# A change to a kernel

A Trainium2 kernel in Tile. Each change is traced through the code before it is run; then its result is given, and at the end why.

## The inputs

From the reference program:

~~~python
kernel_name = 'mk_flamingo_gated_d1_seqx_r4_ec1fc5'
~~~

The reference program's inputs, by name, type and shape:

~~~text
x: float32 [32, 256, 256]
ctx_1024: float32 [32, 77, 256]
g_xattn: float32 [1]
g_ffn: float32 [1]
L0_xattn_ln_g: float32 [256]
L0_xattn_ln_b: float32 [256]
L0_xattn_w_in: float32 [1024, 256]
L0_xattn_wp_w1: float32 [128, 256]
L0_xattn_wp_b1: float32 [128]
L0_xattn_wp_ln_g: float32 [128]
L0_xattn_wp_ln_b: float32 [128]
L0_xattn_wp_w2: float32 [3, 128]
L0_xattn_wp_b2: float32 [3]
L0_xattn_w_out: float32 [256, 1024]
L0_xattn_b_out: float32 [256]
L0_ffn_Wq: float32 [256, 256]
L0_ffn_Wk: float32 [256, 256]
L0_ffn_Wv: float32 [256, 256]
L0_ffn_Wo: float32 [256, 256]
L0_ffn_Wff: float32 [256, 256]
~~~

## The kernel

This version passes the check below. Parts that the changes do not touch are left out, as marked.

~~~python
from contextlib import ExitStack
import concourse.bass as bass
import concourse.tile as tile
from concourse import mybir
from concourse.masks import make_identity
from concourse._compat import with_exitstack
F32 = mybir.dt.float32
AF = mybir.ActivationFunctionType
ALU = mybir.AluOpType
AX = mybir.AxisListType
PSUM = bass.MemoryType.PSUM
P = 128
H = 8
HF = 16
EPS = 1e-5
TINY = 1e-24
class InOrder:
    def __init__(self, tc, engine):
        self._tc, self._engine = tc, engine
    def __getattr__(self, name):
        method = getattr(self._engine, name)
        return lambda *args, **kw: self._tc.keep_in_program_order(method(*args, **kw))
# ... lines 23 to 47 left out
):
    nc = tc.nc
    B, S, D = x.shape
    M = cx.shape[1]
    NT = S // P
    NTOK = B * S
    NCTX = B * M
    GB = 4
    HD = H * P
    const = ctx.enter_context(tc.tile_pool(name="const", bufs=1))
    pa = ctx.enter_context(tc.tile_pool(name="pa", bufs=2))
    sw = ctx.enter_context(tc.tile_pool(name="sw", bufs=1))
    dram = ctx.enter_context(tc.tile_pool(name="dram", bufs=2, space=bass.MemoryType.DRAM))
    ps = ctx.enter_context(tc.tile_pool(name="ps", bufs=3, space=PSUM))
    ps_s = ctx.enter_context(tc.tile_pool(name="ps_s", bufs=2, space=PSUM))
    ps_z = ctx.enter_context(tc.tile_pool(name="ps_z", bufs=1, space=PSUM))
# ... lines 64 to 69 left out
    ident = const.tile([P, P], F32, name="ident")
    make_identity(nc, ident)
    ones = const.tile([P, P], F32, name="ones")
    dve.memset(ones, 1.0)
    nhalf = const.tile([P, 16], F32, name="nhalf")
    dve.memset(nhalf, -0.5)
    nquart = const.tile([P, H], F32, name="nquart")
    dve.memset(nquart, -0.25)
    phalf = const.tile([H, 1], F32, name="phalf")
    dve.memset(phalf, 0.5)
    gcol = const.tile([P, 2], F32, name="gcol")
    bcol = const.tile([P, 2], F32, name="bcol")
# ... lines 82 to 84 left out
    gates = const.tile([P, 2], F32, name="gates")
    act.dma_start(out=gates[:, 0:1], in_=g_xattn.partition_broadcast(P))
    act.dma_start(out=gates[:, 1:2], in_=g_ffn.partition_broadcast(P))
    winT = const.tile([P, 2, HD], F32, name="winT")
    woutT = const.tile([P, H, D], F32, name="woutT")
    ffw = {}
    for name in ("q", "k", "v"):
        ffw[name] = const.tile([P, 2, D], F32, name=f"w_{name}")
    w_of = const.tile([P, 2, 2 * D], F32, name="w_of")
    kT_all = const.tile([P, 2, NCTX], F32, name="kT_all")
    mv_x = const.tile([P, B * NT, 2], F32, name="mv_x")
    rstd_x = const.tile([P, B * NT], F32, name="rstd_x")
    nmr_x = const.tile([P, B * NT], F32, name="nmr_x")
    aw = const.tile([P, 2, H], F32, name="aw")
    tg = const.tile([P, 2], F32, name="tg")
    def rsqrt_of(r, v):
        rows, n = v.shape
        pool.tensor_tensor(r, v, nhalf[0:rows, 0:n], ALU.pow)
    def rsqrt(src, v, n, tag, rows=P, least=None):
        r = src.tile([rows, n], F32, tag=tag, name=tag)
        if least is None:
            pool.tensor_scalar(r, v, EPS, None, ALU.add)
        else:
            pool.tensor_scalar(r, v, least, None, ALU.max)
        rsqrt_of(r, r)
        return r
    def mm_tile():
        return ps.tile([P, 512], F32, tag="mm", name="mm")
    def head_stats(src, rows, n, tag):
        st = pa.tile([rows, n, 6], F32, tag=f"{tag}st", name=f"{tag}st")
        for i in range(n):
            dve.bn_stats(st[:, i, :], src(i))
        t = pa.tile([rows, 4, n], F32, tag=f"{tag}t", name=f"{tag}t")
        s, d, m2, n2 = (t[:, i, :] for i in range(4))
        dve.tensor_tensor(s, st[:, :, 1], st[:, :, 4], ALU.add)
        dve.tensor_tensor(d, st[:, :, 1], st[:, :, 4], ALU.subtract)
        dve.tensor_tensor(m2, st[:, :, 2], st[:, :, 5], ALU.add)
        dve.scalar_tensor_tensor(d, d, P / 4.0, d, ALU.mult, ALU.mult)
        dve.scalar_tensor_tensor(s, s, P / 4.0, s, ALU.mult, ALU.mult)
        dve.tensor_tensor(m2, m2, d, ALU.add)
        dve.tensor_tensor(n2, m2, s, ALU.add)
        dve.tensor_scalar(d, m2, P - 1.0, None, ALU.add)
        dve.reciprocal(d, d)
        return m2, n2, d
    def transpose_in(src):
        pt = mm_tile()
        for t in range(NT):
            for c in range(2):
                pe.transpose(
                    pt[:, c * S + t * P : c * S + (t + 1) * P],
                    src[:, t, c * P : (c + 1) * P],
                    ident,
                )
        return pt
    fvx = []
    nrx = const.tile([P, 4, 2 * H], F32, name="nrx")
    kept = [{} for _ in range(B)]
    given = set()
    def run(b, stage, *which):
        key = (b, stage.__name__, which)
        if key not in given:
            given.add(key)
            stage(b, *which)
    def load_x(b):
        xt = pa.tile([P, NT, D], F32, tag="x", name="x", bufs=8)
        nc.sync.dma_start(out=xt, in_=x_v[:, b])
        return xt
    def load_queries(b):
        kept[b]["x"] = load_x(b)
    def norm_inputs(b):
        xn = sw.tile([P, NT, D], F32, tag="wf_n", name="xn")
        for t in range(NT):
            i = b * NT + t
            pool.tensor_scalar(
                xn[:, t, :], kept[b]["x"][:, t, :], mv_x[:, i, 0:1], rstd_x[:, i : i + 1],
                ALU.subtract, ALU.mult,
            )
        kept[b]["xn"] = xn
    def transpose_inputs(b):
# ... lines 164 to 168 left out
        k["xq"] = pa.tile([P, 4, NT, 2, 32], F32, tag="xq", name="xq", bufs=1)
        xb = pa.tile([P, 4, NT * 2, 32], F32, tag="xb", name="xb", bufs=1)
# ... lines 171 to 174 left out
        xd = dram.tile([P, 4, NT * 2 * 32], F32, tag="xd", name="xd")
# ... lines 176 to 181 left out
    def gain_inputs(b):
        k = kept[b]
        if "xq" not in k:
            return
        xT = pa.tile([P, 2, S], F32, tag="xTc", name="xTc", bufs=1)
        k["xTc"] = xT
        xq = k.pop("xq")
        for c in range(2):
            if b < 3:
                engine, out, src = dve, xT[:, c, :], xq[:, c, :]
            else:
                engine = pool
                out = xT[:, c, :].rearrange("p (t i a) -> p i t a", t=NT, a=32)
                src = xq[:, :, :, c, :]
            engine.tensor_scalar(
                out, src, gcol[:, c : c + 1], bcol[:, c : c + 1], ALU.mult, ALU.add
            )
    def halves_due(b):
        def least(b):
            return 2 * ((min(b, B - 1) * M + M - 1) // P + 1)
        return max(least(b), (least(b) + least(b + 1) + 1) // 2) if b >= 0 else 0
    def key_features(b):
        for half in range(halves_due(b - 1), halves_due(b)):
            i, hh = half // 2, half % 2
            rows = min(P, NCTX - i * P)
            if not fvx:
                for tag in ("wA", "wB"):
                    t = sw.tile([P, 2, HD], F32, tag=tag, name="fvx")
# ... lines 210 to 212 left out
            for c in range(2):
                pe.matmul(
                    pf[0:rows, :], lhsT=kT_all[:, c, i * P : i * P + rows],
                    rhs=winT[:, c, hh * 512 : (hh + 1) * 512],
                    start=(c == 0), stop=(c == 1),
                )
            act.copy(fv[:, hh * 512 : (hh + 1) * 512], pf[0:rows, :])
    def measure_keys(b):
        for i in range(halves_due(b - 1) // 2, halves_due(b) // 2):
            rows = min(P, NCTX - i * P)
            fv = fvx[i % 4][0:rows]
            nr = nrx[0:rows, i % 4, :]
            m2, n2, rt = head_stats(lambda h: fv[:, h * P : (h + 1) * P], rows, H, "k")
            pool.tensor_tensor(nr[:, 0:H], n2, nquart[0:rows], ALU.pow)
            dve.scalar_tensor_tensor(nr[:, H : 2 * H], m2, P - 1.0, rt, ALU.min, ALU.mult)
    def align_keys(b):
        k = kept[b]
        k["fv"] = sw.tile([P, 4, D], F32, tag="ct", name="fv", bufs=2).rearrange(
            "p a d -> p (a d)"
        )[0:M]
        k["nr"] = pa.tile([M, 2 * H], F32, tag="nr", name="nr")
        at = 0
# ... lines 235 to 240 left out
    MA = 64
    MR = M - MA
    SL = MA + 32
    def weigh_keys(b):
        k = kept[b]
        k["dk"] = pa.tile([M, H // 2, 2, SL], F32, tag="dk", name="dk", bufs=1)
        pool.tensor_tensor(k["nr"], k["nr"], aw[0:M].rearrange("p w h -> p (w h)"), ALU.mult)
# ... lines 248 to 261 left out
    def transpose_keys(b, hh):
        k = kept[b]
        if hh == 0:
            k["fvT"] = pa.tile([P, H, SL], F32, tag="fvT", name="fvT", bufs=2)
        pt = mm_tile()
        for i in range(4):
            h = hh * 4 + i
            pe.matmul(
                pt[:, i * SL : (i + 1) * SL], lhsT=k["fv"][:, h * P : (h + 1) * P],
                rhs=k["dk"][:, h // 2, h % 2, :], start=True, stop=True,
            )
        out = k["fvT"][:, hh * 4 : hh * 4 + 4, :].rearrange("p h m -> p (h m)")
        (act.copy if hh == 0 else dve.tensor_copy)(out, pt[:, 0 : 4 * SL])
    def paired(pt, k, pair, rhs):
        for c in range(2):
            for i in range(2):
                h = 4 * pair + 2 * c + i
                pe.matmul(
                    pt[MA * i : MA * (i + 1), c * S : (c + 1) * S],
                    lhsT=k["fvT"][:, h, 0:MA], rhs=rhs(h), start=True, stop=True,
                )
    def key_outputs(b, pair):
        k = kept[b]
        if "vw" not in k:
            k["vw"] = pa.tile([P, 5, D], F32, tag="vw", name="vw", bufs=2)
        pg = mm_tile()
        if pair < 2:
            paired(pg, k, pair, lambda h: woutT[:, h, :])
            out = k["vw"][:, 2 * pair : 2 * pair + 2, :].rearrange("p g c -> p (g c)")
            (act.copy if pair == 0 else dve.tensor_copy)(out, pg)
            return
        for i in (1, 0):
            for j in range(4):
                n = 32 if i else MR + 1
                pe.matmul(
                    pg[32 * j : 32 * j + n, 0:D], lhsT=k["fvT"][:, 2 * j + i, MA : MA + n],
# ... lines 298 to 300 left out
    def query_ratios(b):
        k = kept[b]
        k["s"] = pa.tile([P, 5, S], F32, tag="s", name="s", bufs=1)
        k["pr"] = mm_tile()
        for t in range(NT):
            pe.matmul(
                k["pr"][:, t * P : (t + 1) * P], lhsT=qrps[b % 2][t].rearrange("p h w -> p (h w)"),
                rhs=ident, start=(t == 0), stop=False,
            )
    def query_scores(b, pair):
        k = kept[b]
        if pair < 2:
            pg = mm_tile()
            paired(pg, k, pair, lambda h: k["fqT"][:, :, h, :])
            out = k["s"][:, 2 * pair : 2 * pair + 2, :].rearrange("p g q -> p (g q)")
            (act.copy if pair == 0 else dve.tensor_copy)(out, pg)
            return
        pg = k.pop("pr")
        for i in range(2):
            for j in range(4):
# ... lines 321 to 324 left out
                )
        act.copy(k["s"][:, 4, :], pg[:, 0:S])
    def query_features(b, t, hh):
        k = kept[b]
        if hh == 0:
            k["fq", t] = pa.tile([P, HD], F32, tag="fq", name="fq", bufs=2)
        fq = k["fq", t]
        pf = mm_tile()
        for c in range(2):
            pe.matmul(
                pf, lhsT=k["xTc"][:, c, t * P : (t + 1) * P],
                rhs=winT[:, c, hh * 512 : (hh + 1) * 512],
                start=(c == 0), stop=(c == 1),
            )
        if hh == 0:
            act.copy(fq[:, 0:512], pf)
        else:
            dve.tensor_copy(fq[:, 512:1024], pf)
    def scale_queries(b, t):
# ... lines 344 to 346 left out
        rq = pa.tile([P, H], F32, tag="rq", name="rq")
# ... lines 348 to 355 left out
    def turn_queries(b, t):
        k = kept[b]
        if t == 0:
            k["fqT"] = pa.tile([P, S // 32, H, 32], F32, tag="fqT", name="fqT", bufs=1)
        if b < 2:
            for hh in range(2):
                pt = mm_tile()
                for i in range(4):
                    h = hh * 4 + i
                    pe.transpose(
                        pt[:, i * P : (i + 1) * P], k["fq", t][:, h * P : (h + 1) * P], ident
                    )
                (act.copy if hh == 0 else dve.tensor_copy)(
                    k["fqT"][:, 4 * t : 4 * t + 4, hh * 4 : hh * 4 + 4, :],
                    pt.rearrange("p (h i a) -> p i h a", h=4, a=32),
                )
            return
        fb = pa.tile([P, 4, H, 32], F32, tag="fb", name="fb", bufs=2)
# ... lines 374 to 377 left out
        fd = dram.tile([P, 4, H * 32], F32, tag="fd", name="fd")
        nc.sync.dma_start(out=fd, in_=fb.rearrange("p j h a -> p j (h a)"))
        k["fd", t] = fd
    def fetch_queries(b, t):
        k = kept[b]
        if ("fd", t) not in k:
            return
        fd = k.pop(("fd", t))
        for j in range(4):
            nc.sync.dma_start(
                out=k["fqT"][32 * j : 32 * j + 32, 4 * t : 4 * t + 4].rearrange(
                    "p i h a -> p i (h a)"
                ),
                in_=fd[:, j].rearrange("(i p) n -> p i n", p=32),
            )
    def attend(b, t):
        k = kept[b]
        po = mm_tile()
        for c in range(5):
            pe.matmul(
                po[:, 0:D], lhsT=k["s"][:, c, t * P : (t + 1) * P], rhs=k["vw"][:, c, :],
                start=(c == 0), stop=(c == 4),
            )
        dve.scalar_tensor_tensor(
            k["x"][:, t, :], po[:, 0:D], tg[:, 0:1], k["x"][:, t, :], ALU.mult, ALU.add
        )
    def ff_stats(b, t):
        k = kept[b]
        st = pa.tile([P, 6], F32, tag="st2", name="st2", bufs=4)
        mv = pa.tile([P, 2], F32, tag="mv2", name="mv2", bufs=4)
        dve.bn_stats(st, k["x"][:, t, :])
        dve.bn_aggr(mv, st)
        k["mv", t] = mv
        k["rs", t] = rsqrt(pa, mv[:, 1:2], 1, "rs2")
    def ff_norm(b, t):
        k = kept[b]
        if t == 0:
            k["xf"] = pa.tile([P, NT, D], F32, tag="xf", name="xf", bufs=1)
        dve.tensor_scalar(
            k["xf"][:, t, :], k["x"][:, t, :], k["mv", t][:, 0:1], k["rs", t][:, 0:1],
            ALU.subtract, ALU.mult,
        )
    def ff_transpose(b):
        k = kept[b]
        pt = transpose_in(k["xf"])
        xT = pa.tile([P, 2, S], F32, tag="xT", name="xT", bufs=1)
        act.copy(xT.rearrange("p c s -> p (c s)"), pt)
        k["xT"] = xT
    def ff_project(b, which):
        k = kept[b]
        xT = k["xT"]
        pp = mm_tile()
        for co in range(2):
            for c in range(2):
                pe.matmul(
                    pp[:, co * S : (co + 1) * S],
                    lhsT=ffw[which][:, c, co * P : (co + 1) * P],
                    rhs=xT[:, c, :],
                    start=(c == 0),
                    stop=(c == 1),
                )
        if which == "k":
            kT = pa.tile([P, 2, S], F32, tag="kTf", name="kTf", bufs=1)
            act.copy(kT.rearrange("p c s -> p (c s)"), pp)
            k["kTf"] = kT
        else:
            q2 = pa.tile([P, 2, 2, S], F32, tag="q2", name="q2", bufs=1)
            for i in range(2):
                act.mul(q2[:, i].rearrange("p c s -> p (c s)"), pp, par16[:, i : i + 1])
            k["q2"] = q2
    def ff_values(b):
        k = kept[b]
        pp = mm_tile()
        for t in range(NT):
            for c in range(2):
                pe.matmul(
                    pp[:, t * D : (t + 1) * D], lhsT=k["xT"][:, c, t * P : (t + 1) * P],
                    rhs=ffw["v"][:, c, :], start=(c == 0), stop=(c == 1),
                )
        v = pa.tile([P, NT, D], F32, tag="v", name="v", bufs=1)
        act.copy(v.rearrange("p t d -> p (t d)"), pp)
        k["v"] = v
    def scores(b, u):
        k = kept[b]
        g, kt = u // 2, u % 2
        sc = [ps_s.tile([P, 2, 2, S], F32, tag="sc", name="sc") for _ in range(2)]
        for j in range(4):
            rows = slice(32 * j, 32 * j + 32)
            pe.matmul(
                sc[j // 2][:, j % 2, :, :],
                lhsT=k["kTf"][rows, g, kt * P : (kt + 1) * P],
                rhs=k["q2"][rows, :, g, :],
                start=True,
                stop=True,
            )
        for jp in range(2):
            nm = pa.tile([P, 2, 2], F32, tag="nm", name="nm", bufs=4)
            dve.tensor_reduce(nm, sc[jp], AX.X, ALU.max, negate=True)
            k["sc", u, jp] = sc[jp], nm
        k["sums", u] = pa.tile([P, 4, 2], F32, tag="sums", name="sums")
    def exponents(b, u, jp):
        k = kept[b]
        sc, nm = k.pop(("sc", u, jp))
        e = pa.tile([P, 2, 2, S], F32, tag="e", name="e", bufs=5)
        for j in range(2):
            for i in range(2):
                act.activation(
                    e[:, j, i, :], sc[:, j, i, :], AF.Exp, bias=nm[:, j, i : i + 1],
                    accum_out=k["sums", u][:, 2 * jp + j, i : i + 1],
                )
        k["e", u, jp] = e
    def scale_values(b, u):
        k = kept[b]
        g, kt = u // 2, u % 2
        sums = k.pop(("sums", u))
        dve.reciprocal(sums, sums)
        dve.tensor_tensor(
            vzs[u % 2][:, :, 0:4:3, :],
            k["v"][:, kt, g * P : (g + 1) * P].rearrange("p (j i d) -> p j i d", i=2, d=16),
            sums.unsqueeze(3).to_broadcast([P, 4, 2, 16]),
            ALU.mult,
        )
    def mix_values(b, u):
        k = kept[b]
        g, kt = u // 2, u % 2
        if u == 0:
            k["zp"] = ps_z.tile([P, 2, S], F32, tag="zp", name="zp")
        es = [k.pop(("e", u, jp)) for jp in range(2)]
        for i in range(2):
            for j in range(4):
                pe.matmul(
                    k["zp"][32 * j : 32 * j + 32, g, :],
                    lhsT=vzs[u % 2][:, j, 2 * i : 2 * i + 2, :].rearrange("p i d -> p (i d)"),
                    rhs=es[j // 2][:, j % 2, i, :],
                    start=(i == 0 and kt == 0),
                    stop=(i == 1 and kt == NT - 1),
                )
        if b == B - 1 and u % 2:
            if u == 1:
                k["zT"] = pa.tile([P, 2, S], F32, tag="zT", name="zT", bufs=1)
            dve.tensor_copy(k["zT"][:, g, :], k["zp"][:, g, :])
        elif u == 3:
            zT = pa.tile([P, 2, S], F32, tag="zT", name="zT", bufs=1)
            dve.tensor_copy(zT, k.pop("zp"))
            k["zT"] = zT
    def ff_out(b, t):
        k = kept[b]
        pu = mm_tile()
        for c in range(2):
            pe.matmul(
                pu, lhsT=k["zT"][:, c, t * P : (t + 1) * P], rhs=w_of[:, c, :],
                start=(c == 0), stop=(c == 1),
            )
        if t == 0:
            k["nn"] = pa.tile([P, 2, NT], F32, tag="nn", name="nn")
            k["u"] = pa.tile([P, NT, D], F32, tag="u", name="u")
        ge = pa.tile([P, D], F32, tag="ge", name="ge")
        act.activation(
            ge, pu[:, 0:D], AF.Square, accum_out=k["nn"][:, 0, t : t + 1]
        )
        dve.tensor_copy(k["u"][:, t, :], pu[:, D : 2 * D])
    def ff_norm_first(b):
        k = kept[b]
        k["i1"] = rsqrt(pa, k["nn"][:, 0, :], NT, "i1", least=TINY)
        for t in range(NT):
            ge = pa.tile([P, D], F32, tag="ge", name="ge")
            act.activation(
                ge, k["u"][:, t, :], AF.Square, scale=k["i1"][:, t : t + 1],
                accum_out=k["nn"][:, 1, t : t + 1],
            )
    def ff_norm_second(b):
        k = kept[b]
        i2 = rsqrt(pa, k["nn"][:, 1, :], NT, "i2", least=TINY)
        pool.tensor_tensor(i2, i2, k["i1"], ALU.mult)
        k["i2"] = i2
    def ff_gelu(b):
        k = kept[b]
        u, i2 = k["u"], k["i2"]
        for t in range(NT):
            act.activation(u[:, t, :], u[:, t, :], AF.Gelu, scale=i2[:, t : t + 1])
    def warm_exponentials(b):
        dry = pa.tile([1, 1], F32, tag="dry", name="dry")
        act.activation(dry, ones[0:1, 0:1], AF.Exp)
    def ff_add(b):
        u = kept[b]["u"]
        dve.scalar_tensor_tensor(kept[b]["x"], u, tg[:, 1:2], kept[b]["x"], ALU.mult, ALU.add)
        nc.sync.dma_start(out=o_v[:, b], in_=kept[b]["x"])
        kept[b] = None
    def ff_finish(b):
        k = kept[b]
        u, nn = k["u"], k["nn"]
        i1, i2 = [], []
        for t in range(NT):
            i1.append(rsqrt(pa, nn[:, 0, t : t + 1], 1, f"i1{t}", least=TINY))
            ge = pa.tile([P, D], F32, tag="ge", name="ge")
            act.activation(
                ge, u[:, t, :], AF.Square, scale=i1[t], accum_out=nn[:, 1, t : t + 1]
            )
        for t in range(NT):
            i2.append(rsqrt(pa, nn[:, 1, t : t + 1], 1, f"i2{t}", least=TINY))
            pool.tensor_tensor(i2[t], i2[t], i1[t], ALU.mult)
            act.activation(u[:, t, :], u[:, t, :], AF.Gelu, scale=i2[t])
            x = k["x"][:, t, :]
            dve.scalar_tensor_tensor(x, u[:, t, :], tg[:, 1:2], x, ALU.mult, ALU.add)
            nc.sync.dma_start(out=o_v[:, b, t], in_=x)
    xs = {}
    NG = B // 2
    def load_group(g):
        for b in (2 * g, 2 * g + 1):
            xs[b] = load_x(b)
    w_in_n = sw.tile([P, H, D], F32, tag="wA", name="w_in_n")
    w_out_n = sw.tile([P, 2, HD], F32, tag="wB", name="w_out_n")
    def load_w_in(i):
        nc.sync.dma_start(
            out=w_in_n[:, 4 * i : 4 * i + 4, :],
            in_=w_in.rearrange("(h d) k -> d h k", d=P)[:, 4 * i : 4 * i + 4, :],
        )
    def load_w_out():
        nc.sync.dma_start(out=w_out_n, in_=w_out.rearrange("(c p) e -> p c e", p=P))
    wf_n = sw.tile([P, 2, D], F32, tag="wf_n", name="wf_n")
    def load_ff(*pairs):
        for w_t, w in pairs:
            nc.sync.dma_start(out=w_t, in_=w.rearrange("(c p) o -> p c o", p=P))
    cts = {}
    def load_ctx(g):
        ct = sw.tile([P, 4, D], F32, tag="ct", name="ct", bufs=2)
        n = min(4, NCTX // P - 4 * g)
        if n > 0:
            nc.sync.dma_start(
                out=ct[:, 0:n, :],
                in_=c_v[4 * g * P : (4 * g + n) * P].rearrange("(t p) d -> p t d", p=P),
            )
        if n < 4:
            nc.sync.dma_start(out=ct[0 : NCTX % P, n, :], in_=c_v[(4 * g + n) * P : NCTX])
        cts[g] = ct
# ... lines 613 to 619 left out
    grow = sw.tile([P, D], F32, name="grow")
    w1_n = sw.tile([P, D], F32, name="w1_n")
    w2_n = sw.tile([3, P], F32, name="w2_n")
    b1_r = sw.tile([1, P], F32, name="b1_r")
    b2_r = sw.tile([1, 3], F32, name="b2_r")
    bo_n = sw.tile([1, D], F32, name="bo_n")
    wpg = sw.tile([H, P], F32, name="wpg")
    wpb = sw.tile([H, P], F32, name="wpb")
    def load_small():
        nc.sync.dma_start(out=grow, in_=ln_g.partition_broadcast(P))
        nc.sync.dma_start(out=w1_n, in_=wp_w1)
        nc.sync.dma_start(out=w2_n, in_=wp_w2)
        nc.sync.dma_start(out=b1_r, in_=wp_b1.unsqueeze(0))
        nc.sync.dma_start(out=b2_r, in_=wp_b2.unsqueeze(0))
        nc.sync.dma_start(out=bo_n, in_=b_out.unsqueeze(0))
        nc.sync.dma_start(out=wpg, in_=wp_ln_g.partition_broadcast(H))
        nc.sync.dma_start(out=wpb, in_=wp_ln_b.partition_broadcast(H))
    xns = []
    for i in range(5):
        xn = sw.tile([P, D + 1], F32, name=f"xna{i}")
        pool.memset(xn[:, D : D + 1], 1.0)
        xns.append(xn)
    gram = ps_s.tile([P, 2, 2, S], F32, tag="sc", name="sc").rearrange("p c i s -> p c (i s)")
    def x_stats(first, last):
        for k in range(first, last):
            st = sw.tile([P, 6], F32, tag="st", name="st", bufs=4)
            dve.bn_stats(st, xs[k // NT][:, k % NT, :])
            dve.bn_aggr(mv_x[:, k, :], st)
    def x_scales(first, last):
        cols = slice(first, last)
        r = rstd_x[:, cols]
        pool.tensor_scalar(r, mv_x[:, cols, 1], 1.0 + EPS, EPS * EPS, ALU.mult, ALU.add)
        rsqrt_of(r, r)
        nm = nmr_x[:, cols]
        pool.tensor_scalar(nm, mv_x[:, cols, 0], -1.0, None, ALU.mult)
        pool.tensor_tensor(nm, nm, r, ALU.mult)
    def x_norm(k):
        act.activation(
            xns[k % 5][:, 0:D], xs[k // NT][:, k % NT, :], AF.Identity,
            bias=nmr_x[:, k : k + 1], scale=rstd_x[:, k : k + 1],
        )
    def x_gram(k):
        xn = xns[k % 5]
        for c in range(2):
            pe.matmul(
                gram[:, c, 0 : D + 1 - c * P],
                lhsT=xn[:, c * P : (c + 1) * P],
                rhs=xn[:, c * P : D + 1],
                start=(k == 0),
                stop=(k == B * NT - 1),
            )
    mvs = {}
    ksum = sw.tile([P, 2, 5], F32, name="ksum")
    def ctx_parts(g):
        return [(t, min(P, NCTX - (4 * g + t) * P)) for t in range(4) if (4 * g + t) * P < NCTX]
    def ctx_stats(g):
        ct = cts[g]
        mv = sw.tile([P, 4, 2], F32, tag="mvc", name="mvc", bufs=2)
        r = sw.tile([P, 4], F32, tag="rc", name="rc", bufs=2)
        parts = ctx_parts(g)
        if parts[-1][1] < P:
            dve.memset(mv, 1.0)
        for t, rows in parts:
            st = sw.tile([P, 6], F32, tag="st", name="st", bufs=4)
            dve.bn_stats(st[0:rows], ct[0:rows, t, :])
            dve.bn_aggr(mv[0:rows, t, :], st[0:rows])
        pool.tensor_scalar(r, mv[:, :, 1], EPS, None, ALU.add)
        rsqrt_of(r, r)
        nm = sw.tile([P, 4], F32, tag="nmc", name="nmc", bufs=2)
        pool.tensor_scalar(nm, mv[:, :, 0], -1.0, None, ALU.mult)
        pool.tensor_tensor(nm, nm, r, ALU.mult)
        mvs[g] = mv, nm, r
    def ctx_norm(g):
        ct = cts[g]
        mv, nm, r = mvs[g]
        for t, rows in ctx_parts(g):
            c, r_t = ct[0:rows, t, :], r[0:rows, t : t + 1]
            if t % 2:
                act.activation(c, c, AF.Identity, bias=nm[0:rows, t : t + 1], scale=r_t)
            else:
                (dve if t == 2 else pool).tensor_scalar(
                    c, c, mv[0:rows, t, 0:1], r_t, ALU.subtract, ALU.mult
                )
    def ctx_transpose(g, c):
        pt = mm_tile()
        n = 0
        for t, rows in ctx_parts(g):
            pe.transpose(
                pt[:, t * P : t * P + rows], cts[g][0:rows, t, c * P : (c + 1) * P],
                ident[0:rows, 0:rows],
            )
            n += rows
        act.activation(
            kT_all[:, c, 4 * g * P : 4 * g * P + n], pt[:, 0:n], AF.Identity,
            bias=bcol[:, c : c + 1], scale=gcol[:, c : c + 1],
            accum_out=ksum[:, c, g : g + 1],
        )
    def transpose_w_in(c, hh):
        pt = mm_tile()
        for i in range(4):
            pe.transpose(
                pt[:, i * P : (i + 1) * P], w_in_n[:, hh * 4 + i, c * P : (c + 1) * P], ident
            )
        act.copy(winT[:, c, hh * 512 : (hh + 1) * 512], pt)
    def transpose_w_out(hp):
        pt = mm_tile()
        for i in range(4):
            h, c = hp * 2 + i // 2, i % 2
            pe.transpose(
                pt[:, i * P : (i + 1) * P], w_out_n[:, c, h * P : (h + 1) * P], ident
            )
        act.copy(woutT[:, hp * 2 : hp * 2 + 2, :].rearrange("p h c -> p (h c)"), pt)
    w1T = sw.tile([P, 2, P], F32, name="w1T")
    w2T = sw.tile([P, 3], F32, name="w2T")
    def transpose_predictor():
        pt = mm_tile()
        for c in range(2):
            pe.transpose(pt[:, c * P : (c + 1) * P], w1_n[:, c * P : (c + 1) * P], ident)
        pe.transpose(pt[:, 2 * P : 2 * P + 3], w2_n, ident[0:3, 0:3])
        act.copy(w1T.rearrange("p c o -> p (c o)"), pt[:, 0 : 2 * P])
        act.copy(w2T, pt[:, 2 * P : 2 * P + 3])
    woT = sw.tile([P, 2, D], F32, tag="gs", name="woT")
    def transpose_wo():
        pt = mm_tile()
        for c in range(2):
            for co in range(2):
                pe.transpose(
                    pt[:, c * D + co * P : c * D + (co + 1) * P],
                    w_of[:, co, c * P : (c + 1) * P],
                    ident,
                )
        act.copy(woT.rearrange("p c o -> p (c o)"), pt)
    def multiply_wo_wff():
        pt = mm_tile()
        for co in range(2):
            for c in range(2):
                pe.matmul(
                    pt[:, co * D : (co + 1) * D],
                    lhsT=woT[:, c, co * P : (co + 1) * P],
                    rhs=wf_n[:, c, :],
                    start=(c == 0),
                    stop=(c == 1),
                )
        dve.tensor_copy(w_of[:, :, D : 2 * D], pt.rearrange("p (c o) -> p c o", c=2))
    wcs = []
    def centre_w_in(c):
        if c == 0:
            for _ in range(2):
                wcs.append(pa.tile([P, HD], F32, tag="e", name="wc", bufs=5))
        wm = sw.tile([P, H], F32, tag="wm", name="wm", bufs=2)
        winT_h = winT[:, c, :].rearrange("p (h d) -> p h d", d=P)
        dve.tensor_reduce(wm, winT_h, AX.X, ALU.add)
        dve.tensor_scalar(wm, wm, 1.0 / P, None, ALU.mult)
# ... lines 773 to 778 left out
    bias_t = const.tile([P, D], F32, name="bias_t")
    def gate():
        act.activation(tg, gates, AF.Tanh)
    def lay_out_bias():
        pt = mm_tile()
        pe.matmul(pt[0:32, 0:D], lhsT=sel, rhs=bo_n, start=True, stop=True)
        dve.tensor_copy(bias_t[0:32, :], pt[0:32, 0:D])
    par = const.tile([P, 2], F32, name="par")
    par16 = const.tile([P, 2], F32, name="par16")
    qrps, vzs = [], []
    for i in range(2):
        qrps.append([const.tile([P, H, 16], F32, name=f"qrp{i}{t}") for t in range(NT)])
        vzs.append(const.tile([P, 4, 4, 16], F32, name=f"vz{i}"))
    eyes = const.tile([M, 2, SL], F32, name="eyes")
    offd = sw.tile([P, P], F32, name="offd")
    sel = sw.tile([1, 32], F32, name="sel")
# ... lines 795 to 817 left out
    between = {
        1: [(transpose_w_in, 0, 0), (transpose_w_in, 1, 0), (ctx_stats, 0)],
        2: [(transpose_w_in, 0, 1), (transpose_w_in, 1, 1), (load_w_out,), (load_small,)],
        3: [(ctx_norm, 0), (load_ctx, 1)],
        4: [
            (gate,), (load_ff, (w_of[:, :, 0:D], Wo)), (ctx_transpose, 0, 0),
# ... lines 824 to 845 left out
        last = min(first + 2, 4) if first < 4 else 8
# ... lines 847 to 869 left out
    sums_x = sw.tile([P, 2], F32, name="sums_x")
    for c in range(2):
        dve.tensor_copy(sums_x[:, c : c + 1], gram[:, c, D - c * P : D - c * P + 1])
    lb = sw.tile([P, 2, 2], F32, name="lb")
    gx = sw.tile([P, 2], F32, name="gx")
# ... lines 875 to 877 left out
    bl = sw.tile([P, 2, 2], F32, name="bl")
# ... lines 879 to 881 left out
    pt = mm_tile()
# ... lines 883 to 885 left out
    lbT = pa.tile([P, 2 * D], F32, tag="fb", name="lbT", bufs=2)[0:2]
    dve.tensor_copy(lbT, pt[0:2, :])
    gs = sw.tile([P, 2, D], F32, tag="gs", name="gs")
# ... lines 889 to 895 left out
    pt = mm_tile()
# ... lines 897 to 905 left out
    qk = sw.tile([P, 2, 2], F32, name="qk")
    dve.scalar_tensor_tensor(qk[:, :, 0], gx, 1.0 / NTOK, bcol, ALU.mult, ALU.add)
    dve.tensor_reduce(qk[:, :, 1], ksum, AX.X, ALU.add)
    dve.tensor_scalar(qk[:, :, 1], qk[:, :, 1], 1.0 / NCTX, None, ALU.mult)
    run(0, query_features, 0, 0)
    run(0, measure_keys)
    run(0, align_keys)
    pt = mm_tile()
    pe.transpose(pt[:, 0:P], gs[:, 0, P:D], ident)
    act.copy(gs[:, 1, 0:P], pt[:, 0:P])
    pt = mm_tile()
    for h in range(H):
        for c in range(2):
            pe.matmul(
                pt[:, 2 * h : 2 * h + 2],
                lhsT=winT[:, c, h * P : (h + 1) * P],
                rhs=qk[:, c, :],
                start=(c == 0),
                stop=(c == 1),
            )
    feat = sw.tile([P, 2, H], F32, name="feat")
    dve.tensor_copy(feat, pt[:, 0 : 2 * H].rearrange("p (h w) -> p w h", w=2))
    y = [pa.tile([P, HD], F32, tag="e", name="y", bufs=5) for _ in range(2)]
    def correlate(co, hh):
        cs = slice(hh * 512, (hh + 1) * 512)
        pt = mm_tile()
        for c in range(2):
            pe.matmul(
                pt, lhsT=gs[:, c, co * P : (co + 1) * P], rhs=wcs[c][:, cs],
                start=(c == 0), stop=(c == 1),
            )
        if co == 0:
            dve.tensor_copy(y[co][:, cs], pt)
        else:
            act.copy(y[co][:, cs], pt)
    correlate(0, 0)
    pt = mm_tile()
    for c in range(2):
        pe.matmul(
            pt[0:H, 0:P], lhsT=feat[:, c, :], rhs=w1T[:, c, :], start=(c == 0), stop=False
        )
    pe.matmul(pt[0:H, 0:P], lhsT=ones[0:1, 0:H], rhs=b1_r, start=False, stop=True)
    h1 = sw.tile([H, P], F32, name="h1")
    dve.tensor_copy(h1, pt[0:H, 0:P])
    sth = sw.tile([H, 6], F32, name="sth")
    mvh = sw.tile([H, 2], F32, name="mvh")
# ... lines 952 to 958 left out
    dve.tensor_tensor(h1, h1, wpb, ALU.add)
    dve.tensor_scalar(h1, h1, 0.0, None, ALU.max)
    run(0, query_features, 0, 1)
    correlate(1, 1)
    pt = mm_tile()
    pe.transpose(pt[:, 0:H], h1, ident[0:H, 0:H])
    h1T = sw.tile([P, H], F32, name="h1T")
    dve.tensor_copy(h1T, pt[:, 0:H])
    fcs = sw.tile([P, H], F32, name="fcs")
    def square_up(hh):
        pt = mm_tile()
        for i in range(4):
            hs = slice((hh * 4 + i) * P, (hh * 4 + i + 1) * P)
            for c in range(2):
                pe.matmul(
# ... lines 974 to 976 left out
        fc = pa.tile([P, 4, P], F32, tag="fb", name="fc", bufs=2)
# ... lines 978 to 993 left out
    pt = mm_tile()
    pe.matmul(pt[0:H, 0:3], lhsT=h1T, rhs=w2T, start=True, stop=False)
    pe.matmul(pt[0:H, 0:3], lhsT=ones[0:1, 0:H], rhs=b2_r, start=False, stop=True)
    lg = sw.tile([H, 3], F32, name="lg")
    dve.tensor_copy(lg, pt[0:H, 0:3])
    lm = sw.tile([H, 1], F32, name="lm")
    dve.tensor_reduce(lm, lg, AX.X, ALU.max, negate=True)
    square_up(1)
    lsum = sw.tile([H, 1], F32, name="lsum")
    act.activation(lg, lg, AF.Exp, bias=lm, accum_out=lsum)
    dve.reciprocal(lsum, lsum)
    dve.tensor_scalar(lg, lg, lsum[:, 0:1], None, ALU.mult)
    run(0, query_features, 1, 1)
    run(0, turn_queries, 0)
    pt = mm_tile()
    pe.matmul(pt[0:H, 0:1], lhsT=fcs, rhs=ones[:, 0:1], start=True, stop=True)
    ds = sw.tile([H, 1], F32, name="ds")
    dve.tensor_copy(ds, pt[0:H, 0:1])
    pool.tensor_tensor(ds, ds, phalf, ALU.pow)
    act.activation(ds, ds, AF.Exp, scale=-5.0 / (P * P))
    run(1, transpose_inputs)
    hw = sw.tile([H, 1], F32, name="hw")
# ... lines 1016 to 1018 left out
    dg = sw.tile([H, 2, H], F32, name="dg")
    dve.tensor_scalar(dg[:, 0, :], ident[0:H, 0:H], hw[:, 0:1], None, ALU.mult)
    dve.tensor_scalar(dg[:, 1, :], ident[0:H, 0:H], lg[:, 2:3], 4.0, ALU.mult, ALU.mult)
    pt = mm_tile()
    pe.matmul(
        pt[:, 0 : 2 * H], lhsT=ones[0:H, :], rhs=dg.rearrange("p w h -> p (w h)"),
        start=True, stop=True,
    )
    dve.tensor_copy(aw.rearrange("p w h -> p (w h)"), pt[:, 0 : 2 * H])
# ... lines 1028 to 1038 left out
    run(2, norm_inputs)
    run(0, query_ratios)
    for pair in range(3):
        run(0, query_scores, pair)
    run(1, measure_keys)
    run(1, align_keys)
    run(0, attend, 0)
    run(0, ff_stats, 0)
    run(0, attend, 1)
    run(1, query_features, 1, 0)
    run(0, ff_stats, 1)
    run(0, ff_norm, 0)
    run(0, ff_norm, 1)
    run(1, weigh_keys)
    run(1, scale_keys)
    run(1, query_features, 1, 1)
    run(0, ff_transpose)
    run(1, scale_queries, 0)
    run(1, scale_queries, 1)
    run(0, ff_project, "k")
    run(0, ff_project, "q")
    run(1, transpose_keys, 0)
    run(1, transpose_keys, 1)
    run(0, scores, 0)
    run(0, exponents, 0, 0)
    run(0, ff_values)
    run(0, exponents, 0, 1)
    run(2, transpose_inputs)
    for pair in (2, 0, 1):
        run(1, key_outputs, pair)
    run(1, turn_queries, 0)
    run(0, scale_values, 0)
    run(2, query_features, 0, 0)
    run(1, turn_queries, 1)
    cycle = [
        (4, load_queries),
        (-1, mix_values, 3),
        (0, scores, 0),
        (3, norm_inputs),
        (0, exponents, 0, 0),
        (-1, ff_out, 0),
        (-1, ff_out, 1),
        (0, exponents, 0, 1),
        (2, measure_keys),
        (2, align_keys),
        (2, query_features, 0, 0),
        (0, scale_values, 0),
        (2, query_features, 0, 1),
        (1, query_ratios),
        (-1, ff_norm_first),
        (-1, ff_norm_second),
        (0, scores, 1),
        (1, query_scores, 0),
        (0, exponents, 1, 0),
        (1, query_scores, 1),
        (1, query_scores, 2),
        (0, exponents, 1, 1),
        (0, mix_values, 0),
        (2, weigh_keys),
        (2, scale_queries, 0),
        (3, transpose_inputs),
        (2, query_features, 1, 0),
        (0, scale_values, 1),
        (2, query_features, 1, 1),
        (0, scores, 2),
        (0, exponents, 2, 0),
        (0, mix_values, 1),
        (2, scale_keys),
        (1, attend, 0),
        (1, ff_stats, 0),
        (1, attend, 1),
        (0, exponents, 2, 1),
        (1, ff_norm, 0),
        (1, ff_stats, 1),
        (0, scale_values, 2),
        (2, transpose_keys, 0),
        (2, transpose_keys, 1),
        (1, ff_norm, 1),
        (2, scale_queries, 1),
        (3, key_features),
        (1, ff_transpose),
        (-1, ff_gelu),
        (2, warm_exponentials),
        (0, scores, 3),
        (0, mix_values, 2),
        (2, key_outputs, 2),
        (2, key_outputs, 0),
        (2, key_outputs, 1),
        (2, turn_queries, 0),
        (0, exponents, 3, 0),
        (1, ff_project, "k"),
        (0, exponents, 3, 1),
        (1, ff_project, "q"),
        (1, ff_values),
        (2, turn_queries, 1),
        (2, fetch_queries, 0),
        (2, fetch_queries, 1),
        (0, scale_values, 3),
        (3, gain_inputs),
        (-1, ff_add),
    ]
    last = [
        (-1, mix_values, 3),
        (0, scores, 0),
        (0, exponents, 0, 0),
        (-1, ff_out, 0),
        (-1, ff_out, 1),
        (0, exponents, 0, 1),
        (0, scores, 1),
        (0, scale_values, 0),
        (0, exponents, 1, 0),
        (0, exponents, 1, 1),
        (0, scores, 2),
        (0, mix_values, 0),
        (0, scale_values, 1),
        (0, exponents, 2, 0),
        (0, exponents, 2, 1),
        (0, scores, 3),
        (0, mix_values, 1),
        (0, scale_values, 2),
        (-1, ff_norm_first),
        (-1, ff_norm_second),
        (0, exponents, 3, 0),
        (0, mix_values, 2),
        (0, exponents, 3, 1),
        (0, scale_values, 3),
        (0, mix_values, 3),
        (-1, ff_gelu),
        (0, ff_out, 0),
        (0, ff_out, 1),
        (-1, ff_add),
        (0, ff_finish),
    ]
    for n in range(-4, B):
        for ahead, stage, *which in last if n == B - 1 else cycle:
            if 0 <= n + ahead < B:
                run(n + ahead, stage, *which)
_INS = [
    "x", "ctx_1024", "g_xattn", "g_ffn",
    "L0_xattn_ln_g", "L0_xattn_ln_b", "L0_xattn_w_in",
    "L0_xattn_wp_w1", "L0_xattn_wp_b1", "L0_xattn_wp_ln_g", "L0_xattn_wp_ln_b",
    "L0_xattn_wp_w2", "L0_xattn_wp_b2", "L0_xattn_w_out", "L0_xattn_b_out",
    "L0_ffn_Wq", "L0_ffn_Wk", "L0_ffn_Wv", "L0_ffn_Wo", "L0_ffn_Wff",
]
_OUTS = [((32, 256, 256), "float32")]
def kernel(**inputs):
    import numpy as _np
    import concourse.bacc as _bacc
    import concourse.tile as _tile
    from concourse import mybir as _mybir
    from concourse.bass_utils import run_bass_kernel_spmd as _run
    nc = _bacc.Bacc("TRN2", target_bir_lowering=False, num_devices=1)
    arrays, args = {}, []
    for name in _INS:
        a = _np.ascontiguousarray(inputs[name])
        arrays[f"in_{name}_dram"] = a
        args.append(nc.dram_tensor(f"in_{name}_dram", a.shape, _mybir.dt.from_np(a.dtype), kind="ExternalInput").ap())
    for i, (shape, dtype) in enumerate(_OUTS):
        dt = _mybir.dt.from_np(_np.dtype(dtype))
        args.append(nc.dram_tensor(f"out_{i}_dram", shape, dt, kind="ExternalOutput").ap())
# ... lines 1199 to 1204 left out
~~~

## The check

Each version is built for the chip and then run in the instruction-level simulator with its race detector on. The run must end, and the outputs must be finite and agree with the reference within bounds. A version can fail by a data race, a semaphore race, a deadlock, NaN or inf, wrong values, a read of memory that it has not written, or a refusal by the build. The simulator fills memory that was never written with NaN and refuses most reads of bytes that still belong to an earlier tile. Tile gives a tile its slot at its first write; tiles of one tag take their slots in the order in which the code first writes them, while other ready work may be reordered; a deadlock over slots is found when the kernel is built.

## Change 1, to the kernel above

~~~diff
--- before.py
+++ after.py
@@ -421,7 +421,7 @@
         k = kept[b]
         pt = transpose_in(k["xf"])
         xT = pa.tile([P, 2, S], F32, tag="xT", name="xT", bufs=1)
-        act.copy(xT.rearrange("p c s -> p (c s)"), pt)
+        (dve.tensor_copy if b == B - 1 else act.copy)(xT.rearrange("p c s -> p (c s)"), pt)
         k["xT"] = xT
     def ff_project(b, which):
         k = kept[b]
@@ -443,7 +443,11 @@
         else:
             q2 = pa.tile([P, 2, 2, S], F32, tag="q2", name="q2", bufs=1)
             for i in range(2):
-                act.mul(q2[:, i].rearrange("p c s -> p (c s)"), pp, par16[:, i : i + 1])
+                out, scale = q2[:, i].rearrange("p c s -> p (c s)"), par16[:, i : i + 1]
+                if b == B - 1 and i == 1:
+                    dve.tensor_scalar(out, pp, scale, None, ALU.mult)
+                else:
+                    act.mul(out, pp, scale)
             k["q2"] = q2
     def ff_values(b):
         k = kept[b]
@@ -455,7 +459,7 @@
                     rhs=ffw["v"][:, c, :], start=(c == 0), stop=(c == 1),
                 )
         v = pa.tile([P, NT, D], F32, tag="v", name="v", bufs=1)
-        act.copy(v.rearrange("p t d -> p (t d)"), pp)
+        (dve.tensor_copy if b == B - 1 else act.copy)(v.rearrange("p t d -> p (t d)"), pp)
         k["v"] = v
     def scores(b, u):
         k = kept[b]
@@ -1137,9 +1141,52 @@
         (3, gain_inputs),
         (-1, ff_add),
     ]
-    last = [
+    last_but_one = [
         (-1, mix_values, 3),
         (0, scores, 0),
+        (0, exponents, 0, 0),
+        (-1, ff_out, 0),
+        (-1, ff_out, 1),
+        (0, exponents, 0, 1),
+        (0, scale_values, 0),
+        (1, query_ratios),
+        (-1, ff_norm_first),
+        (-1, ff_norm_second),
+        (0, scores, 1),
+        (1, query_scores, 0),
+        (0, exponents, 1, 0),
+        (1, query_scores, 1),
+        (1, query_scores, 2),
+        (0, exponents, 1, 1),
+        (0, mix_values, 0),
+        (0, scale_values, 1),
+        (0, scores, 2),
+        (0, exponents, 2, 0),
+        (0, mix_values, 1),
+        (1, attend, 0),
+        (1, ff_stats, 0),
+        (1, attend, 1),
+        (0, exponents, 2, 1),
+        (1, ff_norm, 0),
+        (1, ff_stats, 1),
+        (0, scale_values, 2),
+        (0, scores, 3),
+        (1, ff_norm, 1),
+        (0, mix_values, 2),
+        (1, ff_transpose),
+        (-1, ff_gelu),
+        (0, warm_exponentials),
+        (0, exponents, 3, 0),
+        (1, ff_project, "k"),
+        (0, exponents, 3, 1),
+        (1, ff_project, "q"),
+        (1, ff_values),
+        (0, scale_values, 3),
+        (-1, ff_add),
+    ]
+    last = [
+        (0, scores, 0),
+        (-1, mix_values, 3),
         (0, exponents, 0, 0),
         (-1, ff_out, 0),
         (-1, ff_out, 1),
@@ -1170,7 +1217,7 @@
         (0, ff_finish),
     ]
     for n in range(-4, B):
-        for ahead, stage, *which in last if n == B - 1 else cycle:
+        for ahead, stage, *which in {B - 2: last_but_one, B - 1: last}.get(n, cycle):
             if 0 <= n + ahead < B:
                 run(n + ahead, stage, *which)
 _INS = [
~~~

### Trace

1. Hunks, in the diff's order.
 - `ff_transpose`: for b = 31 the copy of PSUM tag `mm` into `xT` (tag `xT`, bufs=1, 2 KiB per partition) moves from `act` to `dve`.
 - `ff_project`, "q" branch: for b = 31, half i = 1 of `q2` (tag `q2`, bufs=1) is written by `dve.tensor_scalar` with `par16[:, 1:2]`; half 0 stays on `act`.
 - `ff_values`: for b = 31 the copy of PSUM into `v` (tag `v`, bufs=1) moves to `dve`.
 - New list `last_but_one`, used at n = 30 in place of `cycle`.
 - `last`: `(0, scores, 0)` now precedes `(-1, mix_values, 3)`.
 - The loop header selects the list by n through a dictionary.

2. Selection. The output is (32, 256, 256), so B = 32. For n = -4 to 29, `.get(n, cycle)` gives `cycle`, n = 30 gives `last_but_one`, and n = 31 gives `last`. No trip is lost.

3. Does `last_but_one` drop a stage? At n = 30 the entries of `cycle` with ahead 2, 3 or 4 name batches 32 to 34 and are skipped by `if 0 <= n + ahead < B`. The ahead-1 entries are the ratios, three score pairs, two attends, two stats, two norms, the transpose, project k, project q and the values: all 14 are in the new list. The ahead-0 entries are four `scores`, eight `exponents`, four `scale_values` and `mix_values` 0 to 2: all are present. The ahead -1 entries (mix 3, two outs, two norms, gelu, add) are present too. Coverage is complete.

4. `(0, warm_exponentials)` at n = 30 has the key (30, "warm_exponentials", ()). At n = 28, `cycle` already ran `(2, warm_exponentials)` for batch 30. `if key not in given` makes the new entry empty, and no result depends on `dry`.

5. Order inside n = 30: `scores` 3 and `mix_values` 2 now come before `ff_transpose`. `scores(30, 3)` takes two `sc` tiles with bufs=2, and their predecessors are read by `exponents` 2,0 and 2,1, both earlier in the list. `mix_values(30, 2)` reads `vzs[0]`, written by `scale_values` 2 just before, and both `e` tiles of u = 2. `scale_values` 3 writes `vzs[1]` after `mix_values` 1 has been issued. These moves introduce no backward wait.

6. Order in `last`: `scores(31, 0)` before `mix_values(30, 3)`. The scores need the `sc` slots read by `exponents(30, 3, *)`, issued at n = 30, and batch 31's `kTf` and `q2`, also issued at n = 30. They touch neither `zp` nor an `e` slot. `zp` of batch 30 is copied out in `mix_values(30, 3)`, before `mix_values(31, 0)` first writes the next `zp` (bufs=1). The swap is closed by that order.

7. Operand rules for the moved writes. The sources are fp32 PSUM, one tensor input each, and the outputs are fp32 SBUF. The Trainium skill's PSUM page lets VectorE read PSUM and allows one tensor input from there; `par16` is a [P, 1] pointer scalar in SBUF. The scaling is the same product that `act.mul` made. No refusal or changed value follows.

8. Slot of `xT` for b = 31. The old `xT` of batch 30 is read by `ff_project(30, ...)` and `ff_values(30)`, TensorE work of trip n = 29. The DVE copy at n = 30 waits only for earlier work. For `q2`, the first write is still `act.mul` with i = 0. The old readers, the matmuls of `scores(30, 3)`, are now earlier in the list, and the DVE half then writes a slot already held. Both close.

9. Slot of `v` for b = 31. The tag has one slot: `v = pa.tile([P, NT, D], F32, tag="v", name="v", bufs=1)`. The old tile is `kept[30]["v"]`, read in `scale_values(30, u)` for u = 0 to 3 by `dve.tensor_tensor(vzs[u % 2]..., k["v"][:, kt, ...], ...)`. Is the last of those reads issued before the new first write? The new list reads `(1, ff_values), (0, scale_values, 3)`. So the code writes `v` of batch 31 first, and `scale_values(30, 3)` reads `v` of batch 30 afterwards.

10. What made that order work before? At a middle trip, n = 10, `ff_values(11)` ends in `act.copy`, whose slot frees once DVE runs `scale_values(10, 3)`. That DVE work needs `sums` of u = 3, filled by `exponents(10, 3, 0)` and `exponents(10, 3, 1)`, both ahead of the copy on ACT. ACT waits, DVE advances, and the slot frees. The wait crosses engines and has no cycle.

11. At n = 30 the copy is `dve.tensor_copy`. It can start only after `v` of batch 30 is released, which depends on every accessor of that tile, `scale_values(30, 3)` among them. That reader is a later `dve` instruction. Could the scheduler move the reader ahead? `InOrder.__getattr__` passes each method's instruction to `self._tc.keep_in_program_order(...)`, which fixes the order within an engine. The lines that bind `dve` are among lines 64 to 69, left out; the printed class and the bare engine names `pe`, `act`, `dve` and `pool`, beside a direct `nc.sync`, indicate that `dve` is such a wrapper. With it, the copy waits for the reader's release while the reader waits for the copy's place in the DVE order. This is a cycle of two, independent of timing.

12. Remaining places: `ff_finish(31)` and `ff_add(30)` keep their relative order in `last`. Unseen lines of `align_keys`, `key_outputs`, `query_scores` and the others named are not part of the diff.

13. Weighing: the order swaps and the `xT` and `q2` moves close. The single `v` slot, with its new writer placed on DVE ahead of its old reader on DVE, does not. The forecast is a deadlock over slots found when the kernel is built, before any simulated value exists. The remaining doubt is whether the unseen binding of `dve` keeps program order.

Verdict before the run: it deadlocks (chance of passing: 6 in 100).

### Result

The version deadlocked.

~~~text
DeadlockException: Deadlock detected!
Tile v_13898 (needed by I-13899, InstTensorCopy from kernel.py::22) is waiting for a slot of tag 'v' (without tag= or offset=, a tile's tag is its name) of pool 'pa' (bufs=1); all of that tag's slots are held by v_13645.
If the tiles on a line above must be live at the same time, raise bufs= for their tag or give some of them another tag.
  line 1246, in kernel: with _tile.TileContext(nc) as tc:
~~~

## Trying a fix

Steps 9 to 11 found it. `v_13898` is batch 31's `v`, needed by the InstTensorCopy I-13899; `v_13645`, batch 30's, holds the one slot. The location `kernel.py::22` is the `keep_in_program_order` lambda, which removes step 11's doubt about `dve`. The old reader must precede the new writer.

~~~diff
--- before.py
+++ after.py
@@ -1181,6 +1181,6 @@
         (0, exponents, 3, 1),
         (1, ff_project, "q"),
+        (0, scale_values, 3),
         (1, ff_values),
-        (0, scale_values, 3),
         (-1, ff_add),
     ]
~~~

Batch 30's last read of `v` now precedes the DVE copy that takes the slot. That read needs `sums` from `exponents` 3, already issued, and `vzs[1]`, last read by `mix_values` 1, also earlier. `xT` and `q2` have only earlier readers, and no tile is added. What remains is a second fault hidden behind this one, in trip 31's swapped order or an unseen line; the `sc`, `e`, `nm` and `zp` counts make that unlikely. Chance of passing: 93 in 100.

The patched version passed the check.

The pass confirms that issuing `scale_values(30, 3)` before `ff_values(31)` removes the deadlock, and that nothing behind it fails in the check; the patched version was not run on a chip. The patch cures the fault and keeps all of change 1's moves. Moving `ff_values(31)` into `last`, ahead of `scale_values(31, 0)`, is another place to mend. No hunk was tested alone.

## Why change 1 failed

A one-slot tag's new first write waits for every reader of the old tile, so no such reader may stand later in the program order of the engine that makes the write. The rule comes from `bufs=1`, `keep_in_program_order` and the message. Before the change the same list order stood, but the copy was `act.copy`: ACT waited while DVE ran on to the reader.

On a chip. The build stops while the instructions are being ordered, so no program exists and nothing reaches a chip.

The trace in hindsight. The forecast of a deadlock was right, and steps 9 to 11 decided it. Recounted: 14 stages of ahead 1, eight `exponents`, four `scale_values`, and batch 30 for `warm_exponentials` at n = 28 all hold.

Step 11 rested on the left-out binding of `dve`; the message's location settles it, as the try says. The trace named no second fault, and the patched version agrees: the moves of `xT` and `q2` and the `scores` swap, which steps 6 and 8 closed, passed together in it.

To carry over. When a first write into a `bufs=1` tag moves to another engine, list the old tile's readers still later in program order; if that engine is kept in program order and one of them sits on it, or waits for work that stands behind the write there, the build deadlocks, though the same order can work across two engines. With more slots, the same holds when every old tile that holds one of the tag's slots has such a reader.
